# A change to a kernel

A Trainium2 kernel in raw Bass. Each change is traced through the code before it is run; then its result is given, and at the end why.

## The inputs

From the reference program:

~~~python
kernel_name = 'mk_conv_attn_hybrid_d2_conv_nhwc256_f9d7fa'
~~~

The reference program's inputs, by name, type and shape:

~~~text
x: float32 [4, 56, 56, 256]
L0_conv_Wq: float32 [256, 32]
L0_conv_bq: float32 [32]
L0_conv_Wk: float32 [256, 32]
L0_conv_bk: float32 [32]
L0_conv_Wv: float32 [256, 256]
L0_conv_bv: float32 [256]
L0_conv_rpb: float32 [8, 13, 13]
L0_conv_Wp: float32 [256, 256]
L0_conv_bp: float32 [256]
L1_attn_w_qkv: float32 [256, 768]
L1_attn_b_qkv: float32 [768]
L1_attn_w_out: float32 [256, 256]
L1_attn_b_out: float32 [256]
L1_ffn_gate_w: float32 [256, 8]
L1_ffn_gate_b: float32 [8]
L1_ffn_w1: float32 [8, 256, 1024]
L1_ffn_b1: float32 [8, 1024]
L1_ffn_w2: float32 [8, 1024, 256]
L1_ffn_b2: float32 [8, 256]
~~~

## The kernel

This version passes the check below. Parts that the changes do not touch are left out, as marked.

~~~python
from contextlib import ExitStack
import numpy as np
import concourse.bass as bass
from concourse import mybir
F32 = mybir.dt.float32
F32R = mybir.dt.float32r
U32 = mybir.dt.uint32
U8 = mybir.dt.uint8
ALU = mybir.AluOpType
ACT = mybir.ActivationFunctionType
AX_X = mybir.AxisListType.X
B, H, W, C = 4, 56, 56, 256
N = H * W
T = B * N
TT = 112
NT = N // TT
GW = 4 * TT
NG = N // GW
CC = C // 128
NH, HD, LR = 8, 32, 4
K7 = 7
RPB = 2 * K7 - 1
SUB = W // K7
HT = N // NH
ROW_BLOCKS, COL_BLOCKS = 4, 7
KEYS, CHUNK, CHUNK_FROM = 280, 98, (0, 98, 182)
KEY_ROW = (0, 11, 25, 36)
KEY_COL = (0, 5, 13, 21, 29, 37, 42)
# ... lines 29 to 38 left out
class Count:
    def __init__(self, eng, sem, base):
        self.eng, self.sem, self.base, self.n = eng, sem, base, 0
    def after(self, instruction):
        self.n += 1
        instruction.then_inc(self.sem, 1)
        self.eng.wait_ge(self.sem, self.base + self.n)
def inverse_root(dve, ch, out, variance, eps, spread, rooted, n):
    dve.tensor_scalar(out, variance, eps, None, ALU.add).then_inc(spread, 1)
    dve.wait_ge(rooted, n)
    ch.after(dve.reciprocal(out, out))
def root(act, out, spread, rooted, n):
# ... lines 51 to 77 stand in the diff
        idle = sb("idle", [128, 2])
        far = sb("far", [128, 9 * KEYS])
# ... lines 80 to 105 stand in the diff
                    j = SUB * tc + s
                    w0 = window_start(j, W)
                    at = w0 - KEY_COL[tc]
                    pool.dma_start(S["toeplitz"][c, s, :, at:at + K7], rn[:, w0 - j + K7 - 1:w0 - j + 2 * K7 - 1])\
                        .then_inc(tables_written, 16)
            pool.wait_ge(tables_written, 16 * (NH + 1 + 3 * SUB))
            for rk in range(3):
                rb = ROW_CASE.index(rk)
                for i in range(14):
                    r = 14 * rb + i
                    w0 = window_start(r, H)
                    at, dr = 14 * (w0 - KEY_ROW[rb]), w0 - r + K7 - 1
                    for c in range(3):
                        src = S["toeplitz"][c].rearrange("s (h r) w -> h s (r w)", h=NH)[:, :, 14 * dr:14 * (dr + K7)]
                        pool.dma_start(S["bias"][:, 3 * rk + c, SUB * i:SUB * i + SUB, at:at + 14 * K7], src)\
                            .then_inc(tables_written, 16)
# ... lines 122 to 242 stand in the diff
        def sb(name, shape, dt=F32):
            return ctx.enter_context(nc.sbuf_tensor("n0_" + name, shape, dt))
        def sem(name):
            sems.append(nc.alloc_semaphore("n0_" + name))
            return sems[-1]
# ... lines 248 to 254 stand in the diff
        idn = sb("idn", [TT, TT])
        bias = sb("bias", [TT, 4, 9, KEYS])
        qn = sb("qn", [128, SUB, HT])
        kn = sb("kn", [128, SUB, HT])
        qp = sb("qp", [128, NBLK, TT], F32R)
        kp = sb("kp", [128, H, W], F32R)
        vt = sb("vt", [CHUNK, 2, COL_BLOCKS, 3, 128])
# ... lines 262 to 268 left out
        PS = ctx.enter_context(nc.psum_tensor("n0_ps", [128, 8, 512], F32))
        consts, zeroed, loaded, placed = sem("consts"), sem("zeroed"), sem("loaded"), sem("placed")
# ... lines 271 to 273 left out
        normed, turned, copied = sem("normed"), sem("turned"), sem("copied")
        mixed, out_read, stored = sem("mixed"), sem("out_read"), sem("stored")
        steps = sem("steps")
        def since(eng, semaphore, it, each, k):
            if not isinstance(it, int) or it * each + k > 0:
                eng.wait_ge(semaphore, it * each + k)
        def turn_bank(m):
            return PT + m % 3
        def bank_free_at(m):
            return m - 3 if m >= 3 else (U - 1, U - 3, U - 2)[m] - U
        block = ctx.enter_context(nc.Block())
        @block.sync
# ... lines 286 to 298 stand in the diff
                    at = slice(14 * KEY_ROW[rb] + CHUNK_FROM[m] + skip, 14 * KEY_ROW[rb] + CHUNK_FROM[m] + CHUNK)
                    sp.dma_start(vt[skip:CHUNK, rb % 2, :, m, :], S["vw"][b, g][:, at, :].rearrange("x p d -> p x d"))\
                      .then_inc(v_loaded[rb % 2], 16)
            def load_bias(g, rk):
                for hh in range(4):
                    sp.dma_start(bias[:, hh, 3 * rk:3 * rk + 3, :],
                                 S["bias"][4 * g + hh, 3 * rk:3 * rk + 3].rearrange("o p f -> p o f"))\
                      .then_inc(bias_loaded[rk], 16)
            def store(g, b, it, rb):
                sp.wait_ge(out_read, it * NBLK + 7 * (rb + 1))
                sp.sem_inc(steps, 1)
                since(sp, stored, it, 4 * 16, 16 * rb)
                if not isinstance(it, int):
                    sp.sem_inc(steps, 1)
                at = slice(14 * W * rb, 14 * W * (rb + 1))
                sp.dma_start(S["y0T"][b * 2 + g][:, at], yT[:, at]).then_inc(stored, 16)
            def body(g, b, before, after, switch=False, switched=False):
                it = g * B + b
                for rb in range(ROW_BLOCKS):
                    since(sp, mixed, it, NBLK, 7 * rb)
                    if not isinstance(it, int):
                        sp.sem_inc(steps, 1)
                    if rb < ROW_BLOCKS - 1:
                        load_values(g, b, rb + 1)
                    elif after is not None:
                        load_values(after[0], after[1], 0)
# ... lines 325 to 328 left out
                    if rb == 0 and after is not None:
                        sp.wait_ge(placed, it * 8 + 8)
                        if not isinstance(it, int):
                            sp.sem_inc(steps, 1)
                        load_qk(*after)
                    if switch and rb == 1:
                        load_bias(1, 0)
                    if switch and rb == 3:
# ... lines 337 to 347 stand in the diff
            with sp.Fori(1, B - 1) as b:
                body(0, b, (0, b - 1), (0, b + 1))
            body(0, B - 1, (0, B - 2), (1, 0), switch=True)
            body(1, 0, (0, B - 1), (1, 1), switched=True)
            with sp.Fori(1, B - 1) as b:
                body(1, b, (1, b - 1), (1, b + 1))
            body(1, B - 1, (1, B - 2), None)
            store(1, B - 1, ITS - 1, ROW_BLOCKS - 1)
            sp.wait_ge(stored, ITS * ROW_BLOCKS * 16)
        @block.gpsimd
        def _(pool):
            def place(it, rb):
                r0, r1 = PIECES[rb]
                pool.tensor_copy(qp[:, COL_BLOCKS * rb:COL_BLOCKS * (rb + 1), :].rearrange("p x (i s) -> p x i s", s=SUB),
                                 qn[:, :, 98 * rb:98 * (rb + 1)].rearrange("p s (i x) -> p x i s", x=COL_BLOCKS))\
# ... lines 363 to 369 stand in the diff
                place(0, rb)
            with pool.Fori(1, ITS) as it:
                pool.wait_ge(loaded, (it + 1) * NLOAD)
                for rb in range(ROW_BLOCKS):
                    pool.wait_ge(scored, it * U - U + 28 * (rb + 1))
                    pool.sem_inc(steps, 1)
                    place(it, rb)
        @block.tensor
        def _(pe):
            def scores(it, n):
                rb, tc = divmod(n, COL_BLOCKS)
# ... lines 381 to 383 left out
                for hh in range(4):
                    rows = slice(32 * hh, 32 * hh + 16)
# ... lines 386 to 388 left out
            def turn(it, n):
                for hh in range(4):
                    m = 4 * n + hh
                    pe.wait_ge(normed, it * U + m + 1)
                    since(pe, copied, it, U, bank_free_at(m) + 1)
                    for c, k0 in enumerate(CHUNK_FROM):
                        last = pe.transpose(PS[0:CHUNK, turn_bank(m), TT * c:TT * c + TT], P[:, m % 8, k0:k0 + CHUNK],
                                            idn[:, :])
                    last.then_inc(turned, 1)
            def mix(it, n):
                rb, tc = divmod(n, COL_BLOCKS)
                pe.wait_ge(copied, it * U + 4 * n + 4)
# ... lines 401 to 420 left out
            pe.wait_ge(zeroed, 3)
# ... lines 422 to 428 left out
        def _(dve):
            def maxima(it, n):
                rb, tc = divmod(n, COL_BLOCKS)
                case = 3 * ROW_CASE[rb] + COL_CASE[tc]
                for hh in range(4):
# ... lines 434 to 436 left out
                    dve.sem_inc(steps, 1)
# ... lines 438 to 440 left out
            def normalise(it, n, pair):
                m = 4 * n + 2 * pair
                dve.wait_ge(exped, it * U + m + 2)
                dve.reciprocal(rc[:, m % 8:m % 8 + 2], rs[:, m % 8:m % 8 + 2]).then_inc(inverted, 1)
                dve.wait_ge(inverted, it * (U // 2) + m // 2 + 1)
                for k in (m, m + 1):
                    dve.tensor_scalar(P[:, k % 8, :], P[:, k % 8, :], rc[:, k % 8:k % 8 + 1], None, ALU.mult)\
                       .then_inc(normed, 1)
            def read_out(it, n):
                rb, tc = divmod(n, COL_BLOCKS)
                dve.wait_ge(mixed, it * NBLK + n + 1)
                if tc == 0:
                    since(dve, stored, it, 4 * 16, 16 * (rb - 3))
                dve.tensor_copy(yT[:, 14 * W * rb:14 * W * (rb + 1)].rearrange("p (i c) -> p i c", c=W)[:, :, 8 * tc:8 * tc + 8],
                                PS[:, OUT, 0:TT].rearrange("p (i s) -> p i s", s=SUB)).then_inc(out_read, 1)
            def body(it, first, fresh):
                for n in range(NBLK):
                    if fresh and n in (0, 7, 21):
                        dve.wait_ge(bias_loaded[(0, 7, 21).index(n)], (it // B + 1) * 64)
                    maxima(it, n)
                    normalise(it, n, 0)
                    if n >= 2:
                        read_out(it, n - 2)
# ... lines 464 to 469 stand in the diff
                body(it, False, False)
            body(B, False, True)
            with dve.Fori(B + 1, ITS) as it:
                body(it, False, False)
            read_out(ITS - 1, NBLK - 2)
            read_out(ITS - 1, NBLK - 1)
        @block.scalar
        def _(act):
            def exponentials(it, n):
                for hh in range(4):
                    m = 4 * n + hh
                    act.wait_ge(maxed, it * U + m + 1)
                    since(act, turned, it, U, m - 7)
                    act.activation(P[:, m % 8, :], sm[:, hh, :], ACT.Exp, bias=mx[:, m % 8:m % 8 + 1], scale=-1.0,
                                   accum_out=rs[:, m % 8:m % 8 + 1]).then_inc(exped, 1)
            def copy_turned(it, n):
                since(act, mixed, it, NBLK, n - 1)
                for hh in range(4):
                    m = 4 * n + hh
                    act.wait_ge(turned, it * U + m + 1)
                    act.activation(PTs[:, m % 8, :], PS[0:CHUNK, turn_bank(m), 0:3 * TT], ACT.Copy).then_inc(copied, 1)
# ... lines 491 to 497 left out
    nc.clear_and_free_semaphores(sems)
    nc.all_engine_barrier()
def layer0_output(nc, A, S):
    with ExitStack() as ctx:
        def sb(name, shape, dt=F32):
            return ctx.enter_context(nc.sbuf_tensor("o0_" + name, shape, dt))
        def sem(name):
            return ctx.enter_context(nc.semaphore("o0_" + name))
        QB = 4
        G = B * NG
        RL, RT, RS = 4, 4, 3
        idn = sb("idn", [TT, TT])
        wp = sb("wp", [128, CC, C])
        wqkv = sb("wqkv", [128, CC, 3 * C])
        bqk = sb("bqk", [128, QB])
        bpb = sb("bpb", [TT, C])
        bvb = sb("bvb", [TT, C])
# ... lines 515 to 517 left out
        xT = sb("xT", [128, 2, CC, GW])
        stats = sb("stats", [TT, 2, 4, 6])
        mv = sb("mv", [TT, 2, 4, 2])
        rstd = sb("rstd", [TT, 2, 4])
        high = sb("high", [128, RS, QB, GW], F32R)
        low = sb("low", [128, RS, QB, GW], F32R)
        vs = sb("vs", [TT, RS, 4, C])
        idle = sb("idle", [TT, 2])
        PS = ctx.enter_context(nc.psum_tensor("o0_ps", [128, 8, 512], F32))
        PROJ, TURN, QK, VAL = 0, 2, 4, 6
        consts, scaled = sem("consts"), sem("scaled")
        loaded = [sem("loaded%d" % k) for k in range(RL)]
# ... lines 530 to 532 left out
        biased, made, summed, normed = sem("biased"), sem("made"), sem("summed"), sem("normed")
        turned, copied, chain = sem("turned"), sem("copied"), sem("chain")
        spread, rooted = sem("spread"), sem("rooted")
        qk_made, qk_high, qk_split = sem("qk_made"), sem("qk_high"), sem("qk_split")
        v_made, v_read = sem("v_made"), sem("v_read")
        block = ctx.enter_context(nc.Block())
        @block.sync
        def _(sp):
            def load(k):
# ... lines 542 to 546 left out
                at = slice(GW * g, GW * g + GW)
# ... lines 548 to 556 left out
            def store_qkv(k):
                b, g = divmod(k, NG)
                at = slice(GW * g, GW * g + GW)
# ... lines 560 to 574 left out
            sp.dma_start(bqk[:, :], A["b_qkv"][0:2 * C].rearrange("(q p) -> p q", p=128),
                         allow_slow_non_contiguous=True).then_inc(consts, 16)
# ... lines 577 to 615 left out
            def turn(k):
                pe.wait_ge(normed, 4 * k + 4)
                for c in range(CC):
                    if k >= 1:
                        pe.wait_ge(copied, CC * (k - 1) + c + 1)
                    for u in range(4):
                        last = pe.transpose(PS[:, TURN + c, TT * u:TT * u + TT], xn[:, k % 2, u, 128 * c:128 * c + 128],
                                            idn[:, :])
                    last.then_inc(turned, 1)
# ... lines 625 to 656 left out
            def take_turned(k):
                for c in range(CC):
                    act.wait_ge(turned, CC * k + c + 1)
                    if k >= 2 and c == 0:
                        act.wait_ge(v_made, 2 * (k - 2) + 2)
                    act.activation(xT[:, k % 2, c, :], PS[:, TURN + c, 0:GW], ACT.Copy).then_inc(copied, 1)
            def high_of(k, q):
                n = QB * k + q
                if k >= RS and q == 0:
                    act.wait_ge(qkv_stored[k % RS], QKV_STORES * (k // RS))
                act.wait_ge(qk_made, n + 1)
                act.activation(high[:, k % RS, q, :], PS[:, QK + n % 2, 0:GW], ACT.Identity, bias=bqk[:, q:q + 1])\
                   .then_inc(qk_high, 1)
# ... lines 670 to 705 left out
            def normalise(k):
                dve.wait_ge(rooted, k + 1)
                ch.after(dve.reciprocal(rstd[:, k % 2, :], rstd[:, k % 2, :]))
                if k >= 2:
                    dve.wait_ge(turned, CC * (k - 2) + CC)
                for u in range(4):
                    dve.tensor_scalar(xn[:, k % 2, u, :], ts[:, k % RT, u, :], mv[:, k % 2, u, 0:1],
                                      rstd[:, k % 2, u:u + 1], ALU.subtract, ALU.mult).then_inc(normed, 1)
            def low_of(k, q):
                n = QB * k + q
                if k >= RS and q == 0:
                    dve.wait_ge(qkv_stored[k % RS], QKV_STORES * (k // RS))
                dve.wait_ge(qk_high, n + 1)
                dve.scalar_tensor_tensor(low[:, k % RS, q, :], PS[:, QK + n % 2, 0:GW], bqk[:, q:q + 1],
                                         high[:, k % RS, q, :].bitcast(F32), ALU.add, ALU.subtract).then_inc(qk_split, 1)
            def value(k, half):
                n = 2 * k + half
                if k >= RS and half == 0:
                    dve.wait_ge(qkv_stored[k % RS], QKV_STORES * (k // RS))
                dve.wait_ge(v_made, n + 1)
                dve.tensor_tensor(vs[:, k % RS, 2 * half:2 * half + 2, :],
                                  PS[0:TT, VAL + half, 0:2 * C].rearrange("p (u c) -> p u c", u=2),
                                  bvb[:, :].unsqueeze(1).to_broadcast([TT, 2, C]), ALU.add).then_inc(v_read, 1)
# ... lines 729 to 746 left out
def layer1_attend(nc, A, S):
    with ExitStack() as ctx:
        def sb(name, shape, dt=F32):
            return ctx.enter_context(nc.sbuf_tensor("a1_" + name, shape, dt))
        def sem(name):
            return ctx.enter_context(nc.semaphore("a1_" + name))
# ... lines 753 to 756 left out
        PAIRS = KT // 2
# ... lines 758 to 764 left out
        idn = sb("idn", [128, 128])
# ... lines 766 to 781 left out
        PS = ctx.enter_context(nc.psum_tensor("a1_ps", [128, 8, 512], F32))
        MAX, MIX, SUM = 3, 6, 7
        consts, cleared = sem("consts"), sem("cleared")
# ... lines 785 to 787 left out
        keyed, topped, chain, top_turned = sem("keyed"), sem("topped"), sem("chain"), sem("top_turned")
# ... lines 789 to 792 left out
        stored = [sem("stored0"), sem("stored1")]
        steps = sem("steps")
        CHAIN = 5
# ... lines 796 to 871 left out
            def load_values(m, u):
                t0, t1 = KGROUPS[u]
                full = min(t1, KT - 1)
                sp.dma_start(vt[:, t0:full, :], S["v1"][m, 128 * t0:128 * full, :].rearrange("(t p) d -> p t d", p=128))                  .then_inc(v_loaded[V_PART[u]], 16)
                if t1 == KT:
                    sp.dma_start(vt[0:KTAIL, KT - 1, :], S["v1"][m, 128 * (KT - 1):N, :]).then_inc(v_loaded[V_PART[u]], 16)
# ... lines 878 to 1099 left out
            def invert(q, j, part):
                cols = slice(GW // 4 * part, GW // 4 * (part + 1))
                if part == 0:
                    dve.wait_ge(sums_taken, q * NG + j + 1)
                dve.reciprocal(sums[:, cols], sums[:, cols]).then_inc(inverted, 1)
# ... lines 1105 to 1201 left out
def layer1_output(nc, A, S):
    with ExitStack() as ctx:
        def sb(name, shape, dt=F32):
            return ctx.enter_context(nc.sbuf_tensor("o1_" + name, shape, dt))
        def sem(name):
            return ctx.enter_context(nc.semaphore("o1_" + name))
        G = B * NG
        RL, RT = 4, 4
        idn = sb("idn", [TT, TT])
# ... lines 1211 to 1217 left out
        xT = sb("xT", [128, 2, CC, GW])
        stats = sb("stats", [TT, 2, 4, 6])
        mv = sb("mv", [TT, 2, 4, 2])
        rstd = sb("rstd", [TT, 2, 4])
        lg = sb("lg", [TT, B * NT, EXP])
        zero = sb("zero", [1, C])
        idle = sb("idle", [TT, 2])
        PS = ctx.enter_context(nc.psum_tensor("o1_ps", [128, 8, 512], F32))
        PROJ, TURN, GATE = 0, 2, 4
        consts = sem("consts")
        loaded = [sem("loaded%d" % k) for k in range(RL)]
        t_stored = [sem("t_stored%d" % k) for k in range(RT)]
        biased, made, summed, normed = sem("biased"), sem("made"), sem("summed"), sem("normed")
        turned, copied, chain = sem("turned"), sem("copied"), sem("chain")
        spread, rooted = sem("spread"), sem("rooted")
        gated, gate_read = sem("gated"), sem("gate_read")
        zeroed, zero_stored, logits_stored = sem("zeroed"), sem("zero_stored"), sem("logits_stored")
# ... lines 1235 to 1324 left out
            def take_turned(k):
                if k >= 2:
                    act.wait_ge(gated, k - 1)
                for c in range(CC):
                    act.wait_ge(turned, CC * k + c + 1)
                    act.activation(xT[:, k % 2, c, :], PS[:, TURN + c, 0:GW], ACT.Copy).then_inc(copied, 1)
# ... lines 1331 to 1356 left out
            def normalise(k):
                dve.wait_ge(rooted, k + 1)
                ch.after(dve.reciprocal(rstd[:, k % 2, :], rstd[:, k % 2, :]))
                if k >= 2:
                    dve.wait_ge(turned, CC * (k - 2) + CC)
                for u in range(4):
                    dve.tensor_scalar(xn[:, k % 2, u, :], ts[:, k % RT, u, :], mv[:, k % 2, u, 0:1],
                                      rstd[:, k % 2, u:u + 1], ALU.subtract, ALU.mult).then_inc(normed, 1)
# ... lines 1365 to 1381 left out
def route(nc, A, S):
    with ExitStack() as ctx:
        def sb(name, shape, dt=F32):
            return ctx.enter_context(nc.sbuf_tensor("r_" + name, shape, dt))
        def sem(name):
            return ctx.enter_context(nc.semaphore("r_" + name))
        J = B * NT
        HALF = J // 2 * EXP
# ... lines 1390 to 1404 left out
        before = sb("before", [TT, EXP, J])
        zeros = sb("zeros", [TT, J])
        token = sb("token", [TT, J])
        rows = sb("rows", [TT, J, 2])
        empty = sb("empty", [112, SLOTS // 112, 2])
        PS = ctx.enter_context(nc.psum_tensor("r_ps", [128, 4, 512], F32))
        loaded, chain, told, counted, shifted = sem("loaded"), sem("chain"), sem("told"), sem("counted"), sem("shifted")
# ... lines 1412 to 1490 left out
def experts(nc, A, S):
    with ExitStack() as ctx:
        def sb(name, shape, dt=F32):
            return ctx.enter_context(nc.sbuf_tensor("e_" + name, shape, dt))
        def sem(name):
            return ctx.enter_context(nc.semaphore("e_" + name))
        FB = FF // 128
        ST = (CAP + 127) // 128
        STAIL = CAP - 128 * (ST - 1)
        SG = (ST + 3) // 4
# ... lines 1501 to 1503 left out
        idn = sb("idn", [128, 128])
# ... lines 1505 to 1513 left out
        tok = sb("tok", [128, 2, ST], U32)
        xg = sb("xg", [128, 2, ST, C])
        xn = sb("xn", [128, 4, C])
        stats = sb("stats", [128, ST, 6])
        mv = sb("mv", [128, ST, 2])
        rstd = sb("rstd", [128, ST])
# ... lines 1520 to 1530 left out
        idle = sb("idle", [128, 2])
        spread, rooted = sem("spread"), sem("rooted")
        PS = ctx.enter_context(nc.psum_tensor("e_ps", [128, 8, 512], F32))
        consts, cleared, told, high_made = sem("consts"), sem("cleared"), sem("told"), sem("high_made")
        gathered = [sem("gathered%d" % g) for g in range(SG)]
        loaded = [sem("loaded0"), sem("loaded1")]
        weights_loaded, weights_split = sem("weights_loaded"), sem("weights_split")
        chain, normed, turned, copied, low_made = sem("chain"), sem("normed"), sem("turned"), sem("copied"), sem("low_made")
# ... lines 1539 to 1543 left out
        steps = sem("steps")
        LN_CHAIN = 3
        CHAIN = LN_CHAIN * SG + 3 * ST
# ... lines 1547 to 1689 left out
        def _(act):
            def take_turned(e, g):
                for c in range(CC):
                    act.wait_ge(turned, e * (CC * SG) + g * CC + c + 1)
                    act.activation(xTh[:, g % 2, c, 0:width(g)], PS[:, c, 0:width(g)], ACT.Copy).then_inc(copied, 1)
            def group_root(e, g):
                root(act, rstd[:, 4 * g:min(4 * g + 4, ST)], spread, rooted, e * SG + g + 1)
            def expert(i, p, more):
                e = 2 * i + p
                act.wait_ge(loaded[p], (i + 1) * 64)
                for g in range(SG):
                    for f in range(FB):
# ... lines 1702 to 1708 left out
                        act.activation(hTh[:, f, 0:width(g)], PS[:, HID[n % RH], 0:width(g)], ACT.Relu,
                                       bias=b1[:, p, f:f + 1]).then_inc(plain_made, 1)
# ... lines 1711 to 1720 left out
            for k in range(CC + 2):
                raw, high, low = first_weights(k)
# ... lines 1723 to 1728 left out
        def _(dve):
# ... lines 1730 to 1738 left out
            def normalise(ch, e, p, g):
# ... lines 1740 to 1768 left out
            def expert(i, p, more):
# ... lines 1770 to 1787 left out
                def finish(t):
# ... lines 1789 to 1794 left out
                    dve.tensor_tensor(o_, o_, xg[0:s, p, t, :], ALU.add).then_inc(finished, 1)
# ... lines 1796 to 1814 left out
                assert ch.n == CHAIN - (0 if more else 2 * LN_CHAIN), ch.n
            tell(0, 0)
            for k in range(CC + 2):
                raw, high, low = first_weights(k)
                dve.wait_ge(high_made, ST // (CC + 2) * (k + 1))
                dve.tensor_tensor(low, raw, high.bitcast(F32), ALU.subtract).then_inc(weights_split, ST // (CC + 2))
            first = Count(dve, chain, 0)
            normalise(first, 0, 0, 0)
            low_of_turned(0, 0)
            normalise(first, 0, 0, 1)
            for_experts(dve, expert)
STAGES = (layer0_project, layer0_attend, layer0_output, layer1_attend, layer1_output, route, experts)
# ... lines 1827 to 1833 stand in the diff
    "t0": [B, N, C],
    "q1": [2, 2 * B, 128, N],
    "k1": [2, 2 * B, 128, N],
    "v1": [2 * B, N, 128],
    "neg": [2, 4 * KT, 128],
    "y1T": [2 * B, 128, N],
    "t1": [T + 1, C],
    "logits": [TT, B * NT, EXP],
    "table": [SLOTS, 2],
}
INPUTS = {
    "x": "x", "L0_conv_Wq": "Wq0", "L0_conv_bq": "bq0", "L0_conv_Wk": "Wk0", "L0_conv_bk": "bk0",
# ... lines 1846 to 1850 left out
def shape_constants():
    one = np.ones((128, 1), np.float32)
    group = C // 32
# ... lines 1854 to 1863 left out
    A = dict(A)
# ... lines 1865 to 1869 left out
def kernel(**inputs):
# ... lines 1871 to 1873 left out
    arrays, A = {}, {}
# ... lines 1875 to 1877 left out
        A[short] = nc.dram_tensor("in_" + short, a.shape, mybir.dt.from_np(a.dtype), kind="ExternalInput").ap()
    A["out"] = nc.dram_tensor("result", (B, H, W, C), F32, kind="ExternalOutput").ap()
    S = {n: nc.dram_tensor("scratch_" + n, s, F32, kind="Internal").ap() for n, s in SCRATCH.items()}
# ... lines 1881 to 1883 left out
~~~

## The check

Each version is built for the chip and then run in the instruction-level simulator with its race detector on. The run must end, and the outputs must be finite and agree with the reference within bounds. A version can fail by a data race, a semaphore race, a deadlock, NaN or inf, wrong values, a read of memory that it has not written, or a refusal by the build. The simulator fills memory that was never written with NaN and refuses most reads of bytes that still belong to an earlier tile. The race detector takes semaphore waits and drains, with what follows from them, as order. Queue order serves between TensorE's matmuls and transposes, except in the row-tile case below; on another engine it does not order a compute instruction's write after an earlier compute instruction's read, whatever the distance. It also counts as data races, when nothing orders them, two engines on one PSUM bank and 32-partition quadrant, reads included; two matmuls from different row tiles of one tiling mode into one bank and quadrant; and two Pool instructions in which different Q7 cores both read or both write the same 16 partitions, the cores being counted from each operand's start partition. A wait on an engine's compute instruction covers its earlier compute instructions. Most reads of SBUF or PSUM bytes last written under another tensor's name are refused, padding included.

## Change 1, to the kernel above

~~~diff
--- before.py
+++ after.py
@@ -51,27 +51,33 @@
     act.wait_ge(spread, n)
     act.activation(out, out, ACT.Sqrt).then_inc(rooted, 1)
 def layer0_project(nc, A, S):
+    sems = []
     with ExitStack() as ctx:
         def sb(name, shape, dt=F32):
             return ctx.enter_context(nc.sbuf_tensor("p0_" + name, shape, dt))
         def sem(name):
-            return ctx.enter_context(nc.semaphore("p0_" + name))
+            sems.append(nc.alloc_semaphore("p0_" + name))
+            return sems[-1]
+        UNITS = CC * NG
+        VT = 32
+        ITEMS = NG + VT
+        TURN, MEAN, QK, VAL = 0, 2, 3, 5
         idn = sb("idn", [TT, TT])
         blk = sb("blk", [128, 128])
+        raw = sb("raw", [128, CC, 64])
         wqk = sb("wqk", [128, CC, 64])
         wv = sb("wv", [128, CC, C])
         bqk = sb("bqk", [64, 1])
         sqk = sb("sqk", [64, 1])
         bvb = sb("bvb", [TT, C])
-        xs = sb("xs", [TT, NT, C])
-        xT = sb("xT", [128, CC, N])
+        xs = sb("xs", [TT, 2, NT, C])
+        xT = sb("xT", [128, 2, CC, N])
         stats = sb("stats", [128, CC, NG, 6])
         mv = sb("mv", [128, CC, 2])
         gm = sb("gm", [128, CC])
         dd = sb("dd", [128, CC])
         vv = sb("vv", [128, CC])
         rstd = sb("rstd", [128, CC])
-        tmp = sb("tmp", [64, 2, GW])
         qkh = sb("qkh", [64, N], F32R)
         qkl = sb("qkl", [64, N], F32R)
         vs = sb("vs", [98, 8, 4 * C])
@@ -80,26 +86,30 @@
         rp = sb("rp", [NH * RPB, RPB])
         rn = sb("rn", [NH * RPB, RPB])
         PS = ctx.enter_context(nc.psum_tensor("p0_ps", [128, 8, 512], F32))
-        consts, loaded, turned, copied = sem("consts"), sem("loaded"), sem("turned"), sem("copied")
+        consts, prepared, turned, copied = sem("consts"), sem("prepared"), sem("turned"), sem("copied")
+        loaded = [[sem("loaded%d%d" % (k, h)) for h in range(2)] for k in range(2)]
         stat, grouped, normed, chain = sem("stat"), sem("grouped"), sem("normed"), sem("chain")
-        qk_made, qk_read, qk_split = sem("qk_made"), sem("qk_read"), sem("qk_split")
-        v_made, v_read, stored, image_done = sem("v_made"), sem("v_read"), sem("stored"), sem("image_done")
+        qk_made, qk_high, qk_split = sem("qk_made"), sem("qk_high"), sem("qk_split")
+        v_made, v_read = sem("v_made"), sem("v_read")
+        qk_stored, v_stored, relaid = sem("qk_stored"), sem("v_stored"), sem("relaid")
         spread, rooted = sem("spread"), sem("rooted")
-        rpb_loaded, filled = sem("rpb_loaded"), sem("tables_ready")
-        tables_written, relaid, steps = sem("tables_written"), sem("relaid"), sem("steps")
-        CHAIN = 5 + NG
-        VT = 32
+        rpb_loaded, filled, tables_written = sem("rpb_loaded"), sem("filled"), sem("tables_written")
+        CONSTS = 16 * 14
+        PREPARED = 2 * CC + 1
+        CHAIN = 7
+        HALVES = ((0, 16), (16, NT))
         block = ctx.enter_context(nc.Block())
         @block.gpsimd
         def _(pool):
-            pool.wait_ge(filled, 1)
+            pool.wait_ge(filled, 2)
+            for h in range(2):
+                pool.wait_ge(loaded[0][h], 16)
             pool.dma_start(S["toeplitz"].rearrange("c s r w -> (c s) (r w)"), far[0:3 * SUB, 0:NH * RPB * 14])\
                 .then_inc(tables_written, 16)
             for h in range(NH):
                 pool.dma_start(S["bias"][h].rearrange("o p f -> p o f"),
                                far[0:TT, :].rearrange("p (o f) -> p o f", o=9)).then_inc(tables_written, 16)
             pool.wait_ge(tables_written, 16 * (NH + 1))
-            pool.wait_ge(filled, 2)
             for c in range(3):
                 tc = COL_CASE.index(c)
                 for s in range(SUB):
@@ -122,121 +132,221 @@
             pool.wait_ge(tables_written, 16 * (NH + 1 + 3 * SUB + 9 * 14))
         @block.sync
         def _(sp):
+            def load(b):
+                if b >= 2:
+                    sp.wait_ge(turned, UNITS * (b - 1))
+                for h, (j0, j1) in enumerate(HALVES):
+                    sp.dma_start(xs[:, b % 2, j0:j1, :], A["x"][b, TT * j0:TT * j1, :].rearrange("(j p) c -> p j c", p=TT))\
+                      .then_inc(loaded[b % 2][h], 16)
+            def store_qk(b):
+                sp.wait_ge(qk_split, NG * (b + 1))
+                for qk in range(2):
+                    rows = slice(32 * qk, 32 * qk + 32)
+                    for term in range(4):
+                        src = (qkh, qkl)[(term // 2, (0, 1, 1, 0)[term])[qk]]
+                        sp.dma_start(S["qk0"][b, qk, :, term].rearrange("h c s t -> (c s) h t"),
+                                     src[rows, :].rearrange("p (h t) -> p h t", h=NH).bitcast(F32)).then_inc(qk_stored, 16)
+            def store_values(b, g):
+                sp.wait_ge(v_read, b * VT + 16 * (g + 1))
+                sp.dma_start(S["v0"][b, g].rearrange("(m t s) d -> t m (s d)", m=4, s=SUB), vs[:, 4 * g:4 * g + 4, :])\
+                  .then_inc(v_stored, 16)
+                sp.wait_ge(v_stored, 16 * (2 * b + g + 1))
+                for tc in range(COL_BLOCKS):
+                    sp.dma_start(S["vw"][b, g, tc].rearrange("(r c) d -> r c d", c=14),
+                                 S["v0"][b, g].rearrange("(r c) d -> r c d", c=W)[:, KEY_COL[tc]:KEY_COL[tc] + 14, :])\
+                      .then_inc(relaid, 16)
             sp.dma_start(rp[:, :], A["rpb"].rearrange("h a b -> (h a) b")).then_inc(rpb_loaded, 16)
-            for dst, src in ((idn[:, :], A["eye"][0:TT, 0:TT]), (blk[:, :], A["group_mean"]),
-                             (wqk[:, :, 0:32], A["Wq0"].rearrange("(c p) n -> p c n", p=128)),
-                             (wqk[:, :, 32:64], A["Wk0"].rearrange("(c p) n -> p c n", p=128)),
+            sp.dma_start(idn[:, :], A["eye"][0:TT, 0:TT]).then_inc(consts, 16)
+            load(0)
+            for dst, src in ((blk[:, :], A["group_mean"]),
+                             (raw[:, :, 0:32], A["Wq0"].rearrange("(c p) n -> p c n", p=128)),
+                             (raw[:, :, 32:64], A["Wk0"].rearrange("(c p) n -> p c n", p=128)),
                              (wv[:, :, :], A["Wv0"].rearrange("(c p) n -> p c n", p=128)),
-                             (bqk[0:32, :], A["bq0"].rearrange("(p a) -> p a", a=1)),
-                             (bqk[32:64, :], A["bk0"].rearrange("(p a) -> p a", a=1)),
                              (sqk[:, :], A["qk_scale"]),
                              (bvb[:, :], A["bv0"].rearrange("(a n) -> a n", a=1).to_broadcast([TT, C]))):
                 sp.dma_start(dst, src).then_inc(consts, 16)
-            with sp.Fori(0, B) as b:
-                sp.dma_start(xs[:, :, :], A["x"][b].rearrange("(j p) c -> p j c", p=TT)).then_inc(loaded, 16)
-                sp.wait_ge(qk_split, (b + 1) * NG)
-                sp.dma_start(S["qk0"][b, 0], qkh[:, :].bitcast(F32)).then_inc(stored, 16)
-                sp.dma_start(S["qk0"][b, 1], qkl[:, :].bitcast(F32)).then_inc(stored, 16)
+            for qk, src in enumerate((A["bq0"], A["bk0"])):
+                for c in range(LR):
+                    at = 32 * qk + SUB * c
+                    sp.dma_start(bqk[at:at + SUB, :], src.rearrange("(s c a) -> c s a", c=LR, a=1)[c],
+                                 allow_slow_non_contiguous=True).then_inc(consts, 16)
+            load(1)
+            for b in range(B):
+                if b + 2 < B:
+                    load(b + 2)
+                store_qk(b)
                 for g in range(2):
-                    sp.wait_ge(v_read, b * VT + 16 * (g + 1))
-                    sp.sem_inc(steps, 1)
-                    sp.dma_start(S["v0"][b, g].rearrange("(m t s) d -> t m (s d)", m=4, s=SUB), vs[:, 4 * g:4 * g + 4, :])\
-                      .then_inc(stored, 16)
-                sp.wait_ge(stored, (b + 1) * 64)
-                sp.sem_inc(image_done, 1)
-                for g in range(2):
-                    for tc in range(COL_BLOCKS):
-                        sp.dma_start(S["vw"][b, g, tc].rearrange("(r c) d -> r c d", c=14),
-                                     S["v0"][b, g].rearrange("(r c) d -> r c d", c=W)[:, KEY_COL[tc]:KEY_COL[tc] + 14, :])\
-                          .then_inc(relaid, 16)
-            sp.wait_ge(relaid, B * 2 * COL_BLOCKS * 16)
+                    store_values(b, g)
+            sp.wait_ge(relaid, 16 * (B * 2 * COL_BLOCKS))
+            sp.wait_ge(qk_stored, 16 * (B * 8))
         @block.tensor
         def _(pe):
-            pe.wait_ge(consts, 144)
-            with pe.Fori(0, B) as b:
-                pe.wait_ge(loaded, (b + 1) * 16)
-                for k in range(CC * NG):
-                    g, c = divmod(k, CC)
-                    if k >= 4:
-                        pe.wait_ge(copied, b * (CC * NG) + k - 3)
-                    for u in range(4):
-                        last = pe.transpose(PS[:, k % 4, TT * u:TT * u + TT], xs[:, 4 * g + u, 128 * c:128 * c + 128],
-                                            idn[:, :])
-                    last.then_inc(turned, 1)
-                for w, what in enumerate((mv[:, :, 0], vv[:, :])):
-                    pe.wait_ge(stat, b * 2 + w + 1)
-                    pe.matmul(PS[:, 4 + w, 0:CC], blk[:, :], what, start=True, stop=True).then_inc(grouped, 1)
-                pe.wait_ge(normed, (b + 1) * CC)
-                for g in range(NG):
-                    if g >= 4:
-                        pe.wait_ge(qk_read, b * NG + g - 3)
-                    for c in range(CC):
-                        last = pe.matmul(PS[0:64, g % 4, 0:GW], wqk[:, c, :], xT[:, c, GW * g:GW * g + GW],
-                                         start=(c == 0), stop=(c == CC - 1))
-                    last.then_inc(qk_made, 1)
-                for j in range(VT):
-                    if j >= 4:
-                        pe.wait_ge(v_read, b * VT + j - 3)
-                    g, m, hh = j // 16, j // 4 % 4, j % 4
-                    tok = HT * (4 * g + hh) + 98 * m
-                    for c in range(CC):
-                        last = pe.matmul(PS[0:98, 4 + j % 4, 0:C], xT[:, c, tok:tok + 98], wv[:, c, :],
-                                         start=(c == 0), stop=(c == CC - 1))
-                    last.then_inc(v_made, 1)
-                pe.wait_ge(image_done, b + 1)
+            def turn(b, k):
+                g, c = divmod(k, CC)
+                if k == 0:
+                    pe.wait_ge(loaded[b % 2][0], 16 * (b // 2 + 1))
+                if k == CC * 4:
+                    pe.wait_ge(loaded[b % 2][1], 16 * (b // 2 + 1))
+                if b * UNITS + k >= 2:
+                    pe.wait_ge(copied, b * UNITS + k - 1)
+                for u in range(4):
+                    last = pe.transpose(PS[:, TURN + k % 2, TT * u:TT * u + TT], xs[:, b % 2, 4 * g + u, 128 * c:128 * c + 128],
+                                        idn[:, :])
+                last.then_inc(turned, 1)
+            def group(b, w):
+                pe.wait_ge(stat, b * 2 + w + 1)
+                pe.matmul(PS[:, MEAN, CC * w:CC * w + CC], blk[:, :], (mv[:, :, 0], vv[:, :])[w], start=True, stop=True)\
+                    .then_inc(grouped, 1)
+            def queries_and_keys(b, g):
+                n = NG * b + g
+                if n >= 2:
+                    pe.wait_ge(qk_split, n - 1)
+                for c in range(CC):
+                    last = pe.matmul(PS[0:64, QK + n % 2, 0:GW], wqk[:, c, :], xT[:, b % 2, c, GW * g:GW * g + GW],
+                                     start=(c == 0), stop=(c == CC - 1))
+                last.then_inc(qk_made, 1)
+            def value(b, j):
+                n = VT * b + j
+                if n >= 3:
+                    pe.wait_ge(v_read, n - 2)
+                g, m, hh = j // 16, j // 4 % 4, j % 4
+                tok = HT * (4 * g + hh) + 98 * m
+                for c in range(CC):
+                    last = pe.matmul(PS[0:98, VAL + n % 3, 0:C], xT[:, b % 2, c, tok:tok + 98], wv[:, c, :],
+                                     start=(c == 0), stop=(c == CC - 1))
+                last.then_inc(v_made, 1)
+            pe.wait_ge(consts, CONSTS)
+            for k in range(UNITS):
+                turn(0, k)
+            group(0, 0)
+            group(0, 1)
+            pe.wait_ge(prepared, PREPARED)
+            for b in range(B):
+                pe.wait_ge(normed, CC * (b + 1))
+                for n in range(ITEMS):
+                    if n < NG:
+                        queries_and_keys(b, n)
+                    else:
+                        value(b, n - NG)
+                    if b + 1 < B:
+                        if n % 2 == 1 and n < 2 * UNITS:
+                            turn(b + 1, n // 2)
+                        if n == 30:
+                            group(b + 1, 0)
+                        if n == 32:
+                            group(b + 1, 1)
         @block.scalar
         def _(act):
-            with act.Fori(0, B) as b:
-                for k in range(CC * NG):
-                    g, c = divmod(k, CC)
-                    act.wait_ge(turned, b * (CC * NG) + k + 1)
-                    act.activation(xT[:, c, GW * g:GW * g + GW], PS[:, k % 4, 0:GW], ACT.Copy).then_inc(copied, 1)
-                root(act, rstd[:, :], spread, rooted, b + 1)
-                act.wait_ge(image_done, b + 1)
+            def take_turned(b, k):
+                g, c = divmod(k, CC)
+                act.wait_ge(turned, b * UNITS + k + 1)
+                act.activation(xT[:, b % 2, c, GW * g:GW * g + GW], PS[:, TURN + k % 2, 0:GW], ACT.Copy).then_inc(copied, 1)
+            def high_of(b, g):
+                n = NG * b + g
+                if g == 0 and b > 0:
+                    act.wait_ge(qk_stored, 16 * 8 * b)
+                act.wait_ge(qk_made, n + 1)
+                act.activation(qkh[:, GW * g:GW * g + GW], PS[0:64, QK + n % 2, 0:GW], ACT.Identity, bias=bqk[:, 0:1])\
+                   .then_inc(qk_high, 1)
+            for k in range(UNITS):
+                take_turned(0, k)
+            root(act, rstd[:, :], spread, rooted, 1)
+            act.wait_ge(prepared, PREPARED)
+            for b in range(B):
+                for n in range(ITEMS):
+                    if n < NG:
+                        high_of(b, n)
+                    if b + 1 < B:
+                        if n % 2 == 1 and n < 2 * UNITS:
+                            take_turned(b + 1, n // 2)
+                        if n == 33:
+                            root(act, rstd[:, :], spread, rooted, b + 2)
         @block.vector
         def _(dve):
+            ch = Count(dve, chain, 0)
+            def collect(b, k):
+                g, c = divmod(k, CC)
+                dve.wait_ge(copied, b * UNITS + k + 1)
+                last = dve.bn_stats(stats[:, c, g, :], xT[:, b % 2, c, GW * g:GW * g + GW])
+                if k == UNITS - 1:
+                    ch.after(last)
+            def means(b):
+                dve.tensor_copy(idle[:, 1:2], idle[:, 0:1])
+                for c in range(CC):
+                    last = dve.bn_aggr(mv[:, c, :], stats[:, c, :, :].rearrange("p g s -> p (g s)"))
+                last.then_inc(stat, 1)
+            def spreads(b):
+                dve.wait_ge(grouped, b * 2 + 1)
+                ch.after(dve.tensor_copy(gm[:, :], PS[:, MEAN, 0:CC]))
+                ch.after(dve.tensor_tensor(dd[:, :], mv[:, :, 0], gm[:, :], ALU.subtract))
+                ch.after(dve.tensor_tensor(dd[:, :], dd[:, :], dd[:, :], ALU.mult))
+                dve.tensor_tensor(vv[:, :], dd[:, :], mv[:, :, 1], ALU.add).then_inc(stat, 1)
+            def variances(b):
+                dve.wait_ge(grouped, b * 2 + 2)
+                dve.tensor_scalar(rstd[:, :], PS[:, MEAN, CC:2 * CC], 1e-5, None, ALU.add).then_inc(spread, 1)
+            def invert(b):
+                dve.wait_ge(rooted, b + 1)
+                ch.after(dve.reciprocal(rstd[:, :], rstd[:, :]))
+            def normalise(b, c):
+                dve.tensor_scalar(xT[:, b % 2, c, :], xT[:, b % 2, c, :], gm[:, c:c + 1], rstd[:, c:c + 1],
+                                  ALU.subtract, ALU.mult).then_inc(normed, 1)
+            def low_of(b, g):
+                n = NG * b + g
+                if g == 0 and b > 0:
+                    dve.wait_ge(qk_stored, 16 * 8 * b)
+                dve.wait_ge(qk_high, n + 1)
+                dve.scalar_tensor_tensor(qkl[:, GW * g:GW * g + GW], PS[0:64, QK + n % 2, 0:GW], bqk[:, 0:1],
+                                         qkh[:, GW * g:GW * g + GW].bitcast(F32), ALU.add, ALU.subtract).then_inc(qk_split, 1)
+            def value(b, j):
+                n = VT * b + j
+                if j % 16 == 0 and b > 0:
+                    dve.wait_ge(v_stored, 16 * (2 * (b - 1) + j // 16 + 1))
+                dve.wait_ge(v_made, n + 1)
+                dve.tensor_tensor(vs[:, j // 4, :].rearrange("p (s h d) -> p s h d", s=SUB, h=4)[:, :, j % 4, :],
+                                  PS[0:98, VAL + n % 3, 0:C].rearrange("p (s d) -> p s d", d=HD),
+                                  bvb[0:98, :].rearrange("p (s d) -> p s d", d=HD), ALU.add).then_inc(v_read, 1)
             dve.memset(idle[:, :], 0.0)
             dve.memset(far[:, :], FAR).then_inc(filled, 1)
             dve.wait_ge(rpb_loaded, 16)
             dve.tensor_scalar(rn[:, :], rp[:, :], -1.0, None, ALU.mult).then_inc(filled, 1)
-            dve.wait_ge(consts, 144)
-            with dve.Fori(0, B) as b:
-                ch = Count(dve, chain, b * CHAIN)
-                for k in range(CC * NG):
-                    g, c = divmod(k, CC)
-                    dve.wait_ge(copied, b * (CC * NG) + k + 1)
-                    last = dve.bn_stats(stats[:, c, g, :], xT[:, c, GW * g:GW * g + GW])
-                ch.after(last)
-                dve.tensor_copy(idle[:, 1:2], idle[:, 0:1])
-                for c in range(CC):
-                    last = dve.bn_aggr(mv[:, c, :], stats[:, c, :, :].rearrange("p g s -> p (g s)"))
-                last.then_inc(stat, 1)
-                dve.wait_ge(grouped, b * 2 + 1)
-                ch.after(dve.tensor_copy(gm[:, :], PS[:, 4, 0:CC]))
-                ch.after(dve.tensor_tensor(dd[:, :], mv[:, :, 0], gm[:, :], ALU.subtract))
-                ch.after(dve.tensor_tensor(dd[:, :], dd[:, :], dd[:, :], ALU.mult))
-                dve.tensor_tensor(vv[:, :], dd[:, :], mv[:, :, 1], ALU.add).then_inc(stat, 1)
-                dve.wait_ge(grouped, b * 2 + 2)
-                inverse_root(dve, ch, rstd[:, :], PS[:, 5, 0:CC], 1e-5, spread, rooted, b + 1)
-                for c in range(CC):
-                    dve.tensor_scalar(xT[:, c, :], xT[:, c, :], gm[:, c:c + 1], rstd[:, c:c + 1],
-                                      ALU.subtract, ALU.mult).then_inc(normed, 1)
-                for g in range(NG):
-                    dve.wait_ge(qk_made, b * NG + g + 1)
-                    t = tmp[:, g % 2, :]
-                    dve.tensor_scalar(t, PS[0:64, g % 4, 0:GW], bqk[:, 0:1], sqk[:, 0:1], ALU.add, ALU.mult)\
-                       .then_inc(qk_read, 1)
-                    dve.wait_ge(qk_read, b * NG + g + 1)
-                    ch.after(dve.tensor_copy(qkh[:, GW * g:GW * g + GW], t))
-                    dve.tensor_tensor(qkl[:, GW * g:GW * g + GW], t, qkh[:, GW * g:GW * g + GW].bitcast(F32),
-                                      ALU.subtract).then_inc(qk_split, 1)
-                for j in range(VT):
-                    dve.wait_ge(v_made, b * VT + j + 1)
-                    dve.tensor_tensor(vs[:, j // 4, :].rearrange("p (s h d) -> p s h d", s=SUB, h=4)[:, :, j % 4, :],
-                                      PS[0:98, 4 + j % 4, 0:C].rearrange("p (s d) -> p s d", d=HD),
-                                      bvb[0:98, :].rearrange("p (s d) -> p s d", d=HD), ALU.add).then_inc(v_read, 1)
-                assert ch.n == CHAIN
-                dve.wait_ge(image_done, b + 1)
+            for k in range(UNITS):
+                collect(0, k)
+            means(0)
+            spreads(0)
+            variances(0)
+            dve.wait_ge(consts, CONSTS)
+            for c in range(CC):
+                for qk in range(2):
+                    cols = slice(32 * qk, 32 * qk + 32)
+                    dve.tensor_scalar(wqk[:, c, cols].rearrange("p (c s) -> p c s", s=SUB),
+                                      raw[:, c, cols].rearrange("p (s c) -> p c s", c=LR),
+                                      (-HD ** -0.5, 1.0)[qk], None, ALU.mult).then_inc(prepared, 1)
+            dve.tensor_tensor(bqk[:, :], bqk[:, :], sqk[:, :], ALU.mult).then_inc(prepared, 1)
+            dve.wait_ge(prepared, PREPARED)
+            invert(0)
+            for c in range(CC):
+                normalise(0, c)
+            for b in range(B):
+                for n in range(ITEMS):
+                    if n < NG:
+                        low_of(b, n)
+                    else:
+                        value(b, n - NG)
+                    if b + 1 < B:
+                        if n % 2 == 1 and n < 2 * UNITS:
+                            collect(b + 1, n // 2)
+                        if n == 28:
+                            means(b + 1)
+                        if n == 30:
+                            spreads(b + 1)
+                        if n == 32:
+                            variances(b + 1)
+                        if n == 34:
+                            invert(b + 1)
+                        if n in (35, 36):
+                            normalise(b + 1, n - 35)
+    nc.clear_and_free_semaphores(sems)
+    nc.all_engine_barrier()
 def layer0_attend(nc, A, S):
     sems = []
     with ExitStack() as ctx:
@@ -248,7 +358,7 @@
         NBLK = ROW_BLOCKS * COL_BLOCKS
         U = 4 * NBLK
         ITS = 2 * B
-        NLOAD = 16 * 32
+        NLOAD = 16 * 8
         NV = 16 * 3
         PIECES = ((0, 11), (11, 25), (25, 36), (36, 56))
         PT, OUT = 4, 7
@@ -286,13 +396,9 @@
         def _(sp):
             def load_qk(g, b):
                 for hh in range(4):
-                    tok = (4 * g + hh) * HT
-                    for term in range(4):
-                        rows = slice(32 * hh + 4 * term, 32 * hh + 4 * term + 4)
-                        sp.dma_start(qn[rows, :, :], S["qk0"][b, term // 2, 0:32, tok:tok + HT]
-                                     .rearrange("(s c) t -> c s t", c=LR)).then_inc(loaded, 16)
-                        sp.dma_start(kn[rows, :, :], S["qk0"][b, (0, 1, 1, 0)[term], 32:64, tok:tok + HT]
-                                     .rearrange("(s c) t -> c s t", c=LR)).then_inc(loaded, 16)
+                    rows = slice(32 * hh, 32 * hh + 16)
+                    sp.dma_start(qn[rows, :, :], S["qk0"][b, 0, 4 * g + hh].rearrange("e c s t -> (e c) s t")).then_inc(loaded, 16)
+                    sp.dma_start(kn[rows, :, :], S["qk0"][b, 1, 4 * g + hh].rearrange("e c s t -> (e c) s t")).then_inc(loaded, 16)
             def load_values(g, b, rb):
                 for m in range(3):
                     skip = 14 if m == 2 else 0
@@ -337,11 +443,11 @@
                         load_bias(1, 1)
                     if switched and rb == 0:
                         load_bias(1, 2)
+            load_values(0, 0, 0)
+            load_bias(0, 0)
+            sp.dma_start(idn[:, :], A["eye"][0:TT, 0:TT]).then_inc(consts, 16)
             sp.wait_ge(zeroed, 3)
             load_qk(0, 0)
-            load_bias(0, 0)
-            load_values(0, 0, 0)
-            sp.dma_start(idn[:, :], A["eye"][0:TT, 0:TT]).then_inc(consts, 16)
             load_bias(0, 1)
             load_bias(0, 2)
             body(0, 0, None, (0, 1))
@@ -363,7 +469,6 @@
                     .then_inc(placed, 1)
                 pool.tensor_copy(kp[:, r0:r1, :].rearrange("p i (x s) -> p (i x) s", s=SUB),
                                  kn[:, :, 7 * r0:7 * r1].rearrange("p s y -> p y s")).then_inc(placed, 1)
-            pool.memset(qn[:, :, :], 0.0).then_inc(zeroed, 1)
             pool.memset(kn[:, :, :], 0.0).then_inc(zeroed, 1)
             pool.wait_ge(loaded, NLOAD)
             for rb in range(ROW_BLOCKS):
@@ -464,6 +569,7 @@
                     elif not first:
                         read_out(it - 1, NBLK - 2 + n)
                     normalise(it, n, 1)
+            dve.memset(qn[:, :, :], 0.0).then_inc(zeroed, 1)
             dve.memset(vt[0:14, :, :, 2, :], 0.0).then_inc(zeroed, 1)
             body(0, True, True)
             with dve.Fori(1, B) as it:
@@ -1827,7 +1933,7 @@
 SCRATCH = {
     "toeplitz": [3, SUB, NH * RPB, 14],
     "bias": [NH, 9, TT, KEYS],
-    "qk0": [B, 2, 64, N],
+    "qk0": [B, 2, NH, 4, LR, SUB, HT],
     "v0": [B, 2, N, 128],
     "vw": [B, 2, COL_BLOCKS, H * 14, 128],
     "y0T": [2 * B, 128, N],
~~~

### Trace

1. The diff in order.
 - `layer0_project` setup: allocated semaphores, `raw` added, `xs` and `xT` doubled, `tmp` removed. Banks become TURN 0-1, MEAN 2, QK 3-4, VAL 5-7. `CONSTS = 16 * 14`, `PREPARED = 2 * CC + 1`.
 - Pool: waits for `filled` 2 and both `loaded[0][h]` before the table DMAs.
 - SP: `load`, `store_qk`, `store_values`; constants loaded in a new split, with `bqk` in pieces.
 - PE, ACT, DVE: image b+1's turning and statistics interleaved into image b's 39 items. Weights and bias are prepared on DVE.
 - `layer0_attend`: `NLOAD = 16 * 8`, two loads per head, opening loads reordered, `qn` memset moved from Pool to DVE.
 - `SCRATCH["qk0"]` becomes `[B, 2, NH, 4, LR, SUB, HT]`.

2. Space per partition in `layer0_project`. `xs` is 2·28·256·4 = 57344 and `xT` is 2·2·3136·4 = 50176. `qkh` and `qkl` add 25088, `vs` 32768, `far` 10080. The small tensors printed add about 6 KB, for about 181 KB in all. The Trainium skill's SBUF page gives about 208 KiB usable, so there is room.

3. Constants. Does `CONSTS` match the DMAs?
 - `sp.dma_start(idn[:, :], ...)` is 1.
 - The tuple loop carries `blk`, `raw[:, :, 0:32]`, `raw[:, :, 32:64]`, `wv`, `sqk`, `bvb`, which is 6.
 - `for qk, src in enumerate((A["bq0"], A["bk0"]))` with `for c in range(LR)` and `LR` = 4 gives 8 pieces, at partitions 0, 8, 16, 24, 32, 40, 48, 56.
 - The total is 15 DMAs, or 240. The waits are `pe.wait_ge(consts, CONSTS)` and `dve.wait_ge(consts, CONSTS)` with 224.
 - The old code had idn, blk, two wqk, wv, two bqk, sqk, bvb: 9, or 144, which matched its wait. The new constant is one DMA short.

4. Does anything order the fifteenth DMA before those waits, or the first fourteen among themselves? SP issues them back to back; the only thing between is `load(0)`, which has no wait for b = 0. The Trainium skill's DMA page says completion is not FIFO per issuing engine, and that a count shared by DMAs in flight can be filled by a later DMA's partial increments. So 224 can be met by any fourteen of the fifteen, or by partial sums of all. The piece left out may be `bqk[56:64]`, `wv`, `raw` or even `idn`. No later wait asks for 240.

5. What is read behind that wait? PE transposes with `idn[:, :]` and multiplies by `blk`. DVE reads `raw`, and `dve.tensor_tensor(bqk[:, :], bqk[:, :], sqk[:, :], ALU.mult)` reads and rewrites all 64 rows of `bqk`. DVE reaches its wait late, after the image-0 statistics, so the data will probably have landed in time. That is timing, not order. PE meets its 224 wait at the very start, with an increment of the same semaphore still unordered against it.

6. Could `loaded` have the same fault? Each of the four semaphores receives one DMA per use. `load(2)` waits for `turned` 14, which needs PE's waits for `loaded[0][0]` and `loaded[0][1]` at 16, so the second increment follows the first. `load(3)` waits for 28 likewise. Pool's wait for 16 can be met only by `load(0)`. Closed.

7. Output semaphores. `qk_stored`: image 1's stores wait for `qk_split` 14, and `low_of(1, 0)` waited for `qk_stored` 128, so the groups of eight are separated. `v_stored` is waited for at 16·(2b+g+1) after each single DMA. `relaid` is waited for only at its total of 56·16. The tables' waits on Pool are unchanged in count. These close.

8. PSUM. Transpose unit b·14+k waits for `copied` b·14+k-1, the copy two units back; 14 is even, so the banks alternate across images. QK item n waits for `qk_split` n-1. That DVE read follows `qk_high`, so ACT and DVE never overlap in banks 3-4. VAL item n waits for `v_read` n-2: n = 3 waits for 1, freeing bank 5; n = 127 waits for 125. In MEAN, group 1 follows the `stat` after DVE's read of `gm`; the next image's group 0 waits for a `stat` issued after `variances`. All separated.

9. SBUF reuse. `take_turned(2, 0)` writes `xT` slot 0 after a PE transpose issued in image 1, behind every image-0 matmul. `stats`, `mv`, `gm` and `rstd` are rewritten after `grouped`, or after products that waited for `normed`. `vs` waits for `v_stored`: j = 0 and j = 16 of image 1 wait for 16 and 32.

10. Does the interleave deadlock? For b = 0, DVE gives `stat` at n = 28, PE groups at n = 30, DVE takes it in at n = 30, PE groups again at 32, DVE `variances` at 32, ACT `root` at 33, `invert` at 34, `normalise` at 35 and 36. PE's value items need only DVE reads three back. The last turn, unit 13, is at n = 27 and its collect is at 27. No cycle.

11. Preparation counts: 2·2 multiplies and one bias product make 5 = `PREPARED`, and PE, ACT and DVE all wait for it. The layout of `wqk` is (c s), and `bqk` piece c lands at 8c, in agreement. The values of `qk_scale` are in left-out lines, so the sign of `-HD ** -0.5` against it cannot be settled.

12. `layer0_attend`. Four heads by two loads is 8 = NLOAD/16. Rows 32hh to 32hh+16 take (e c) = 16, and the stores write term e with (0,1,1,0) for keys, as the old loads did. `zeroed` receives Pool 1 and DVE 2, total 3. The early `load_values(0, 0, 0)` uses `skip = 14` for m = 2, so it misses `vt[0:14, :, :, 2, :]`, which DVE zeroes. Closed.

13. Weighing. The one fault found is the 224 wait against 240 of unordered DMA increments. PE meets it at its first instruction, on every schedule. It is a wait that different increments can meet. The companion data race on `bqk`, `idn` or another constant comes behind the same wait and ranks second, and unlanded data third. The forecast is a semaphore race on `consts`.

Verdict before the run: it fails with a semaphore race (chance of passing: 4 in 100).

### Result

The version failed with a semaphore race.

~~~text
SemaphoreRace: PE (I-366) waits for semaphore $100 p0_consts >= 224, which can be met by SP (I-220) (incremented it to 16), SP (I-223) (incremented it to 32), SP (I-224) (incremented it to 48), SP (I-225) (incremented it to 64), SP (I-226) (incremented it to 80), SP (I-227) (incremented it to 96), SP (I-228) (incremented it to 112), SP (I-229) (incremented it to 128), SP (I-230) (incremented it to 144), SP (I-231) (incremented it to 160), SP (I-232) (incremented it to 176), SP (I-233) (incremented it to 192), SP (I-234) (incremented it to 208), SP (I-235) (incremented it to 224) and also by SP (I-223) (incremented it to 32), SP (I-224) (incremented it to 48), SP (I-225) (incremented it to 64), SP (I-226) (incremented it to 80), SP (I-227) (incremented it to 96), SP (I-228) (incremented it to 112), SP (I-229) (incremented it to 128), SP (I-230) (incremented it to 144), SP (I-231) (increme
~~~

## Trying a fix

Steps 3 and 4 found it: fifteen DMAs against CONSTS = 16 * 14. The message's first set runs from SP (I-220) through I-223 to I-235, fourteen increments reaching 224. The second, cut off in print, omits I-220 and starts at I-223. The wait must count all fifteen.

~~~diff
--- before.py
+++ after.py
@@ -95,5 +95,5 @@
         spread, rooted = sem("spread"), sem("rooted")
         rpb_loaded, filled, tables_written = sem("rpb_loaded"), sem("filled"), sem("tables_written")
-        CONSTS = 16 * 14
+        CONSTS = 16 * 15
         PREPARED = 2 * CC + 1
         CHAIN = 7
~~~

At 240 the waits of PE and DVE need every increment of p0_consts, so no other set can meet them and all constant pieces have landed before use. No further DMA increments it, so 240 is its full total. Space is unchanged. The counts of prepared, qk_stored, v_stored and relaid close on a recount. The remaining risk is a hidden fault in the interleaving or in values that rest on the left-out qk_scale. Chance of passing: 91 in 100.

The patched version passed the check.

The pass confirms that a wait for all fifteen increments closes the race, and that no second fault lay behind it in the simulator; the patched version was not run on a chip. The patch cures the fault: PE and DVE now wait for every constant DMA. It gives up no part of the change and no intended overlap. The printed lines show no other place to mend.

## Why change 1 failed

The rule comes from the message: a wait that different sets of increments can meet is a semaphore race. Before the change, nine DMAs stood against a wait for 144, their full total, and that protected these lines.

A chip is exposed too. The Trainium skill's DMA page says completion is not FIFO per issuing engine and that only the full increment means the data has landed. No run shown here observed a wrong output from it.

The trace in hindsight. Steps 3 and 4 decided it and hold: the count of fifteen DMAs against a wait for fourteen, and the lack of any order among them.

The data race that step 13 ranks second rests on the same short wait. The patched version does not have it, since `CONSTS` is now 240.

Step 11 left the sign of `qk_scale` open because of left-out lines. The pass of the patched version, which differs only in `CONSTS`, settles that doubt for the test's values. It also agrees with the closures in steps 6 to 10 and 12, as far as the simulator checks them.

To carry over. When a change splits or adds DMAs on a shared semaphore, recount every `then_inc`, loops included, and compare the total with the wait: with unordered DMAs, any wait below the full total leaves open which of them have landed.
